# A change to a kernel

A Trainium2 kernel in raw Bass. Each change is traced through the code before it is run; then its result is given, and at the end why.

## The inputs

From the reference program:

~~~python
kernel_name = 'mk_decoder_postln_d1_seqx_r2_1c31dc'
~~~

The reference program's inputs, by name, type and shape:

~~~text
x: float32 [8, 512, 512]
ctx_1024: float32 [8, 512, 512]
L0_attn_qn_w: float32 [512]
L0_attn_qn_b: float32 [512]
L0_attn_q_w: float32 [512, 512]
L0_attn_q_b: float32 [512]
L0_attn_kvn_w: float32 [512]
L0_attn_kvn_b: float32 [512]
L0_attn_kv_w: float32 [512, 1024]
L0_attn_kv_b: float32 [1024]
L0_attn_out_w: float32 [512, 512]
L0_attn_out_b: float32 [512]
L0_attn_ln_w: float32 [32]
L0_attn_ln_b: float32 [32]
L0_attn_rh_w: float32 [512, 1]
L0_attn_rh_b: float32 [1]
L0_xattn_Wq: float32 [512, 512]
L0_xattn_Wk: float32 [512, 512]
L0_xattn_Wv: float32 [512, 512]
L0_ffn_cn_w1: float32 [512, 512]
L0_ffn_cn_b1: float32 [512]
L0_ffn_cn_w2: float32 [512, 256]
L0_ffn_cn_b2: float32 [256]
L0_ffn_cn_w3: float32 [256, 128]
L0_ffn_cn_b3: float32 [128]
L0_ffn_cn_w4: float32 [128, 1]
L0_ffn_cn_b4: float32 [1]
L0_ffn_gc_w1: float32 [512, 256]
L0_ffn_gc_b1: float32 [256]
L0_ffn_gc_w2: float32 [256, 128]
L0_ffn_gc_b2: float32 [128]
L0_ffn_gc_w3: float32 [128, 1]
L0_ffn_gc_b3: float32 [1]
L0_ffn_adaptive_range: float32 [1]
~~~

## The kernel

This version passes the check below. Parts that the changes do not touch are left out, as marked.

~~~python
from contextlib import ExitStack
import numpy as np
import concourse.bass as bass
from concourse import mybir
F32 = mybir.dt.float32
F32R = mybir.dt.float32r
ACT = mybir.ActivationFunctionType
ALU = mybir.AluOpType
AX_X = mybir.AxisListType.X
P = 128
B, S, D = 8, 512, 512
T = S // P
K = D // P
H, HD = 16, 32
G = 4
HG = H // G
GQ = HG * HD
EPS = 1e-5
# ... lines 19 to 40 left out
def rows(dram, b):
    return dram[bass.ds(b, 1)].rearrange("o (t p) d -> p (o t) d", p=P)
class Steps:
    def __init__(self):
        self.base, self.n = 0, 0
# ... lines 46 to 48 left out
    def loop(self, i, per):
        self.start, self.per = self.base + self.n, per
        self.base, self.n = self.start + i * per, 0
    def end(self, passes):
        assert self.n == self.per, (self.n, self.per)
# ... lines 54 to 60 stand in the diff
            return ctx.enter_context(nc.sbuf_tensor("a_" + name, shape, dt))
        def sem(name):
# ... lines 63 to 73 stand in the diff
        norm_wb = sb("norm_wb", [P, 4, K])
        cos = sb("cos", [P, T, HD // 2])
# ... lines 76 to 82 stand in the diff
        shift_x = sb("shift_x", [P, T])
# ... lines 84 to 106 stand in the diff
        raw_kv = probs[:, :, :, :].rearrange("p a b c -> p (a b c)").rearrange(
            "p (k c g n) -> p k c g n", k=K, c=2, g=G)
        raw_q = v[:, :, :, :].rearrange("p a b c -> p (a b c)").rearrange("p (k g n) -> p k g n", k=K, g=G)
        raw_out = raw_kv[:, 0:2].rearrange("p k c g n -> p (k c g n)").rearrange("p (k n) -> p k n", k=K)
        def ps(name):
            return ctx.enter_context(nc.psum_tensor("a_" + name, [P, S], F32))
        bank_max = [ps("max0"), ps("max1"), ps("max2")]
# ... lines 114 to 119 stand in the diff
        x_in, xvar_done, xrstd_done = sem("x_in"), sem("xvar_done"), sem("xrstd_done")
        xshift_done, z_done = sem("xshift_done"), sem("z_done")
        zT_done, zhi_done, zlo_done = sem("zT_done"), sem("zhi_done"), sem("zlo_done")
        qkv_done, qkv_saved = sem("qkv_done"), sem("qkv_saved")
        turned, mean_done, centred, squared = sem("turned"), sem("mean_done"), sem("centred"), sem("squared")
        var_done, n_done = sem("var_done"), sem("n_done")
        nT_done, nThi_done, nTlo_done = sem("nT_done"), sem("nThi_done"), sem("nTlo_done")
        stacked = [sem("stacked%d" % h) for h in range(HG)]
        score_done, max_done, summed = sem("score_done"), sem("max_done"), sem("summed")
        inverted, inverse_done, inverse_saved = sem("inverted"), sem("inverse_done"), sem("inverse_saved")
        maxrow_done, maxrow_saved, maxrow_spread = sem("maxrow_done"), sem("maxrow_saved"), sem("maxrow_spread")
        keyscore_done, exp_done, pv_done = sem("keyscore_done"), sem("exp_done"), sem("pv_done")
        attn_done, attn_high, attnT_done = sem("attn_done"), sem("attn_high"), sem("attnT_done")
        out_done, y_in, y_biased, y_sum, x1_out = sem("out_done"), sem("y_in"), sem("y_biased"), sem("y_sum"), sem("x1_out")
        dve_step, pool_step = sem("dve_step"), sem("pool_step")
        loads_w = [(raw_q[:, k], w["q_w"].rearrange("(k p) (g n) -> p k g n", p=P, n=GQ)[:, k]) for k in range(K)]
        loads_w += [(raw_kv[:, k, c], w["kv_w"].rearrange("(k p) (c g n) -> p k c g n", p=P, c=2, n=GQ)[:, k, c])
                    for k in range(K) for c in range(2)]
        loads = [(norm_wb[:, :, :], w["norm_wb"])]
# ... lines 139 to 148 left out
        def run(eng, unit, steps=None, per=0):
            unit(0, 0, 4, False)
            with eng.Fori(0, B - 2) as b:
                if steps:
                    steps.loop(b, per)
                for g in range(1, G):
                    unit(b, g, 4, True)
                unit(b + 1, 0, 4, True)
            if steps:
                steps.end(B - 2)
            for g in range(1, G):
                unit(B - 2, g, 4, False)
            for g in range(G):
                unit(B - 1, g, G - 1 - g, False)
        @block.sync
        def _(sp):
            def regroup(U, par):
# ... lines 166 to 168 left out
                for h in range(HG):
                    src = slice(h * HD, (h + 1) * HD)
                    for j, c, parts in ((h, 0, (nT_hi, nT_lo, nT_hi)), (HG + h, 1, (nT_hi, nT_hi, nT_lo))):
                        for r, part in enumerate(parts):
                            sp.dma_start(stack[r * HD:(r + 1) * HD, par, j, :].bitcast(F32), part[src, c, :].bitcast(F32)).then_inc(stacked[h], 16)
            def unit(b, g, left, more):
                if g == 0 and counts(b):
                    sp.wait_ge(y_sum, T * b)
                    sp.dma_start(rows(x1, b - 1), y[:, :, :]).then_inc(x1_out, 16)
                if g == 1 and more:
                    sp.wait_ge(zT_done, T * (b + 2))
                    sp.dma_start(z[:, :, :], rows(x, b + 2)).then_inc(x_in, 16)
                if left >= 2:
                    regroup(G * b + g + 2, g % 2)
                if g == 0:
                    if counts(b):
                        sp.wait_ge(x1_out, 16 * b)
                    sp.dma_start(y[:, :, :], rows(x, b)).then_inc(y_in, 16)
            sp.dma_start(z[:, :, :], rows(x, 0)).then_inc(x_in, 16)
            for dst, src in loads:
                sp.dma_start(dst, src).then_inc(load, 16)
            for dst, src in loads_w:
                sp.dma_start(dst, src).then_inc(load_w, 16)
            sp.wait_ge(zT_done, T)
            sp.dma_start(z[:, :, :], rows(x, 1)).then_inc(x_in, 16)
            sp.wait_ge(w_low, 2 * K)
            sp.wait_ge(bias_mm, 1)
            sp.dma_start(raw_out, w["out_w"].rearrange("(k p) n -> p k n", p=P)).then_inc(load_out, 16)
# ... lines 197 to 205 stand in the diff
            nc.gpsimd.memset(ident[:, :], 0.0).then_inc(pool_step, 1)
            pool.wait_ge(pool_step, steps.next())
            nc.gpsimd.affine_select(out=ident[:, :], in_=ident[:, :], compare_op=ALU.not_equal, fill=1.0,
                                    base=0, pattern=[[-1, P]], channel_multiplier=1).then_inc(const_done, 1)
            nc.gpsimd.memset(neg_max[:, :, :], 0.0).then_inc(const_done, 1)
            nc.gpsimd.memset(minus_half[:, :], -0.5).then_inc(pool_step, 1)
            pool.wait_ge(pool_step, steps.next())
            def x_rstd(b):
                pool.wait_ge(xvar_done, b + 1)
                nc.gpsimd.tensor_tensor(rstd_x[:, :], rstd_x[:, :], minus_half[:, 0:T], ALU.pow).then_inc(xrstd_done, 1)
            def rotate(U, s):
# ... lines 217 to 230 left out
                nc.gpsimd.tensor_tensor(nv[:, :, :, 0:HD // 2], a0, a1, ALU.subtract).then_inc(pool_step, 1)
# ... lines 232 to 274 left out
            pool.wait_ge(load, 16 * len(loads))
# ... lines 276 to 286 left out
            for U in range(2):
# ... lines 288 to 290 left out
                    head_norm(U, s)
                if U == 0:
                    x_rstd(1)
# ... lines 294 to 299 stand in the diff
            dve.wait_ge(const_done, 2)
            for half in range(2):
                for h in range(HG):
                    last = nc.vector.tensor_copy(stack[ROW:ROW + HG, half, HG + h, :],
                                                 ident[ROW:ROW + HG, ROW + h:ROW + h + 1].broadcast_to((HG, S)))
            last.then_inc(split_done, 1)
            dve.wait_ge(split_done, 1)
            dve.wait_ge(load, 16 * len(loads))
            def x_stats(b, t):
                if t == 0:
                    dve.wait_ge(x_in, 16 * (b + 1))
# ... lines 311 to 318 left out
                dve.wait_ge(split_done, 1)
# ... lines 320 to 387 left out
            def spread_max(U, par):
                dve.wait_ge(maxrow_saved, 2 * U + 1)
# ... lines 390 to 392 left out
            def invert(U, par):
                dve.wait_ge(summed, T * HG * (U + 1))
# ... lines 395 to 398 left out
                nc.vector.tensor_copy(inverses[:, :, :].rearrange("p t (h i) -> p t h i", h=HG),
                                      sums[:, par].unsqueeze(3).broadcast_to((P, T, HG, HD))).then_inc(inverted, 1)
            def normalise(W):
                dve.wait_ge(pv_done, T * W + T)
                dve.wait_ge(inverse_saved, W + 1)
                nc.vector.tensor_tensor(bank_o[:, :], bank_o[:, :], inverse[:, :], ALU.mult).then_inc(attn_done, 1)
            def attn_low(W, g):
                dve.wait_ge(attn_high, W + 1)
                nc.vector.tensor_tensor(attnT_lo[:, g, :], bank_o[:, :], attnT_hi[:, g, :].bitcast(F32),
                                        ALU.subtract).then_inc(attnT_done, 1)
            def add_out(b, t, bank):
                dve.wait_ge(y_biased, T * b + t + 1)
# ... lines 411 to 419 stand in the diff
                    if left >= 3 and i in SAVE_AFTER[g > 0]:
                        t = SAVE_AFTER[g > 0].index(i)
                        save_qkv(U + 3, (g + 3) % G, t, bank_t[0 if g == 0 else t % 2])
# ... lines 423 to 490 left out
            nc.vector.tensor_tensor(wo_lo[:, :, :], raw_out, wo_hi[:, :, :].bitcast(F32), ALU.subtract).then_inc(w_low, 1)
# ... lines 492 to 496 left out
            spread_max(0, 0)
            for s in range(2):
                turn_low(1, s, bank_t[s])
# ... lines 500 to 506 stand in the diff
                act.wait_ge(xshift_done, b + 1)
                nc.scalar.activation(z[:, t, :], z[:, t, :], ACT.Identity, bias=shift_x[:, t:t + 1],
                                     scale=rstd_x[:, t:t + 1]).then_inc(z_done, 1)
            def z_high(b, t):
                at = slice(t * P, (t + 1) * P)
                act.wait_ge(zT_done, T * b + t + 1)
                if counts(G * T * b):
                    act.wait_ge(qkv_done, G * T * b)
                nc.scalar.activation(zT_hi[:, :, at], bank_exp[t % 2][:, :].rearrange("p (k n) -> p k n", k=K),
                                     ACT.Copy).then_inc(zhi_done, 1)
            def square(U, s):
                c = SIDES[s]
                act.wait_ge(centred, 2 * U + s + 1)
                nc.scalar.activation(turn[:, c, :], n[:, c].rearrange("p n i -> p (n i)"), ACT.Square).then_inc(squared, 1)
            def turn_high(U, s, bank):
# ... lines 522 to 526 left out
                nc.scalar.activation(nT_hi[:, c, :], bank[:, :], ACT.Copy).then_inc(nThi_done, 1)
            def sum_exps(U, par, i):
# ... lines 529 to 532 left out
                nc.scalar.activation(bank_max[i % NB][:, :], bank_max[i % NB][:, :], ACT.Exp,
                                     bias=neg_max[:, t, ROW + h:ROW + h + 1],
                                     accum_out=sums[:, par, t, h:h + 1]).then_inc(summed, 1)
            def save_inverse(U):
# ... lines 537 to 539 left out
                nc.scalar.activation(inverse[:, :], bank_t[0][:, :], ACT.Copy).then_inc(inverse_saved, 1)
            def save_max(U, par):
                act.wait_ge(maxrow_done, U + 1)
                for h in range(2):
                    nc.scalar.activation(stack[ROW:ROW + HG, par, h, :], bank_max[1][ROW:ROW + HG, :],
                                         ACT.Copy).then_inc(maxrow_saved, 1)
# ... lines 546 to 550 left out
                nc.scalar.activation(probs[:, kt % 2, h, :], bank_exp[i % 2][:, :], ACT.Exp).then_inc(exp_done, 1)
            def attn_hi(W, g):
                act.wait_ge(attn_done, W + 1)
# ... lines 554 to 562 stand in the diff
                    for m in within(KS_DONE, i):
                        exps(U, m)
                    if i == ATTN_HIGH_AT and counts(U):
                        attn_hi(U - 1, (g - 1) % G)
# ... lines 567 to 580 left out
            act.wait_ge(load, 16 * len(loads))
# ... lines 582 to 585 left out
            act.wait_ge(load_w, 16 * len(loads_w))
# ... lines 587 to 609 left out
        def _(pe):
            mm = nc.tensor.matmul
# ... lines 612 to 650 left out
            def key_scores(U, par, i):
                kt, h = divmod(i, HG)
                if i < 2:
                    pe.wait_ge(maxrow_saved, 2 * U + i + 1)
# ... lines 655 to 658 left out
                mm(bank_exp[i % 2][:, :], stack[0:ROW + HG, par, HG + h, kt * P:(kt + 1) * P],
                   stack[0:ROW + HG, par, h, :], start=True, stop=True).then_inc(keyscore_done, 1)
            def weigh(U, g, kt):
                pe.wait_ge(exp_done, T * HG * U + HG * (kt + 1))
                if kt == 0 and counts(U):
                    pe.wait_ge(attnT_done, U)
# ... lines 665 to 674 left out
            def project_out(b, t, bank):
                at = slice(t * P, (t + 1) * P)
                for g in range(G):
                    mm(bank[:, :], attnT_hi[:, g, at], wo_hi[:, g, :], start=g == 0, stop=False)
# ... lines 679 to 684 stand in the diff
                one = 1 if g == 0 else 2
                if k == 0:
                    if m == 0 and g == 1:
                        pe.wait_ge(zlo_done, T * (b + 2))
                    if t < one:
                        if t == 1:
                            pe.wait_ge(nTlo_done, 2 * (U + 1) + 2)
                        elif counts(U):
                            pe.wait_ge(inverse_saved, U)
                        else:
                            pe.wait_ge(nTlo_done, 2 * (U + 1) + 1)
# ... lines 696 to 698 left out
            def turn_item(b, g, left, s):
                U = G * b + g
                if left < 3 and s == 0:
                    pe.wait_ge(inverse_saved, U)
                elif left < 3 or g == 0 and s == 1 and not counts(b):
                    pe.wait_ge(nTlo_done, 2 * (U + 1) + s + 1)
                elif g == 0 and s == 1:
                    pe.wait_ge(y_sum, T * b)
# ... lines 707 to 709 left out
            def out_item(b, t):
                U = G * b
                if t == 0:
                    pe.wait_ge(attnT_done, U)
                    pe.wait_ge(nTlo_done, 2 * (U + 1) + 2)
                else:
                    pe.wait_ge(y_sum, T * (b - 1) + t)
# ... lines 717 to 724 left out
            def unit(b, g, left, more):
                U = G * b + g
                for i in range(T * HG):
# ... lines 728 to 730 left out
                    if left >= 3:
                        for m in within(PROJECT_DONE, i):
                            project_item(b, g, m)
                    for m in within(KS_DONE, i):
# ... lines 735 to 740 stand in the diff
                        if left >= 2 and i == TURN_AT[g > 0][s]:
                            turn_item(b, g, left, s)
                    if i == INVERSE_AT:
                        if left >= 2:
                            pe.wait_ge(nTlo_done, 2 * (U + 2) + 1)
                        elif counts(U):
                            pe.wait_ge(inverse_saved, U)
# ... lines 748 to 758 left out
            pe.wait_ge(load, 16 * len(loads))
            pe.wait_ge(load_w, 16 * len(loads_w))
            for g in range(G):
                bank = (bank_max + [bank_o])[g]
                for c in range(3):
                    for k in range(K):
                        src = raw_q[:, k, g, :] if c == 0 else raw_kv[:, k, c - 1, g, :]
# ... lines 766 to 769 left out
            pe.wait_ge(w_low, 2 * K)
            pe.wait_ge(zlo_done, T)
            for g in range(3):
                for t in range(T):
                    if g == 2 and t < 2:
                        pe.wait_ge(nTlo_done, t + 1)
# ... lines 776 to 785 left out
            transpose_max(0)
            for s in range(2):
                pe.wait_ge(qkv_saved, T * 2 + 3 + s)
# ... lines 789 to 800 stand in the diff
    ("pair", "now", 2), ("x_stats", "next", 0), ("kq_out", "now", 1), ("rotate", "now", 2), ("pair", "now", 3),
    ("rotate", "now", 3), ("v", "now", 0), ("x_norm", "next", 0), ("kq_out", "now", 2), ("v", "now", 1),
    ("v_out", "now", 0), ("v_out", "now", 1), ("turn", "next", (0, 0)), ("turn", "next", (0, 1)),
    ("kq_out", "now", 3), ("v", "now", 2), ("v", "now", 3), ("v_out", "now", 2), ("turned", "next", (0, 0)),
    ("scores", "now", 0), ("v_out", "now", 3), ("turned", "next", (0, 1)), ("turn", "next", (0, 2)),
    ("turn", "next", (0, 3)), ("scores", "now", 1), ("mask", "now", 0), ("turned", "next", (0, 2)),
    ("mask", "now", 1), ("scores", "now", 2), ("s_out", "now", 0), ("mask", "now", 2),
    ("turned", "next", (0, 3)), ("turn", "next", (1, 0)), ("turn", "next", (1, 1)), ("scores", "now", 3),
    ("turned", "next", (1, 0)), ("s_out", "now", 1), ("s_out", "now", 2), ("mask", "now", 3),
    ("turned", "next", (1, 1)), ("turn", "next", (1, 2)), ("weigh", "now", 0), ("weigh", "now", 1),
# ... lines 811 to 836 stand in the diff
        v_lo = sb("v_lo", [P, T, D], F32R)
        s_hi = sb("s_hi", [P, T, S], F32R)
        s_lo = sb("s_lo", [P, T, S], F32R)
        def ps(name):
            return ctx.enter_context(nc.psum_tensor("r_" + name, [P, S], F32))
        bank_even, bank_odd = [ps("even0"), ps("even1")], [ps("odd0"), ps("odd1")]
# ... lines 843 to 861 stand in the diff
            ages = {"now": (b, par), "next": (b + 1, 1 - par) if nxt else None}
# ... lines 863 to 873 stand in the diff
                a_batch(do, 2 * i, 0)
                a_batch(do, 2 * i + 1, 1)
            if steps:
                steps.end(B // 2 - 1)
            a_batch(do, B - 2, 0)
            a_batch(do, B - 1, 1, False)
        @block.sync
        def _(sp):
            def load_in(b, par, pairs):
                if counts(16 * pairs):
                    sp.wait_ge(x2_out[par], 16 * pairs)
                sp.dma_start(xn[:, par], rows(x1, b)).then_inc(x_in[par], 16)
                if counts(2 * T * b):
                    sp.wait_ge(t_done, 2 * T * b)
                sp.dma_start(cn[:, :, :], rows(ctx_in, b)).then_inc(c_in, 16)
# ... lines 889 to 900 stand in the diff
                load_in(2 * i + 2, 0, i + 1)
                store(2 * i + 1, 1)
            load_in(B - 1, 1, B // 2 - 1)
            store(B - 2, 0)
            store(B - 1, 1)
            for par in range(2):
                sp.wait_ge(x2_out[par], 16 * (B // 2))
        @block.gpsimd
        def _(pool):
# ... lines 910 to 912 left out
            nc.gpsimd.affine_select(out=ident[:, :], in_=ident[:, :], compare_op=ALU.not_equal, fill=1.0,
                                    base=0, pattern=[[-1, P]], channel_multiplier=1).then_inc(const_done, 1)
            nc.gpsimd.memset(minus_half[:, :], -0.5).then_inc(pool_step, 1)
            pool.wait_ge(pool_step, steps.next())
            def x_rstd(b, par, _):
                pool.wait_ge(xvar_done, b + 1)
                nc.gpsimd.tensor_tensor(rstd[:, :], rstd[:, :], minus_half[:, :], ALU.pow).then_inc(xrstd_done, 1)
            def rotate(b, par, j):
                a = part[:, j % 2]
# ... lines 922 to 928 stand in the diff
            def x_stats(b, par, _):
                dve.wait_ge(x_in[par], 8 * (b - par) + 16)
                for t in range(T):
                    last = nc.vector.bn_stats(stats[:, t, :], xn[:, par, t, :])
# ... lines 933 to 935 left out
                dve.wait_ge(x_in[0], 16)
# ... lines 937 to 941 left out
                nc.vector.tensor_scalar(rstd[:, :], moments[:, :, 1], 1.0, EPS, ALU.mult, ALU.add).then_inc(xvar_done, 1)
            def normalise_x(b, par, _):
                dve.wait_ge(xrstd_done, b + 1)
                for t in range(T):
                    nc.vector.tensor_scalar(xn[:, par, t, :], xn[:, par, t, :], moments[:, t, 0:1], rstd[:, t:t + 1],
                                            ALU.subtract, ALU.mult).then_inc(x_done, 1)
            def turned(b, par, arg):
                m, t = arg
                at = slice(t * P, (t + 1) * P)
                dve.wait_ge(t_hi, 2 * T * b + T * m + t + 1)
                nc.vector.tensor_tensor(inT_lo[:, m, :, at], bank_in[m][t][:, :].rearrange("p (k n) -> p k n", k=K),
# ... lines 953 to 959 stand in the diff
                        dve.wait_ge(s_lo_done, T * b)
                else:
                    dve.wait_ge(kq_lo_done, 4 * b + j - 1)
# ... lines 963 to 965 left out
            def kq_low(b, par, j):
                m, half = divmod(j, 2)
# ... lines 968 to 972 left out
            def v_low(b, par, t):
                dve.wait_ge(v_hi_done, T * b + t + 1)
                nc.vector.tensor_tensor(v_lo[:, t, :], bank_t[t % 2][:, :], v_hi[:, t, :].bitcast(F32),
                                        ALU.subtract).then_inc(v_lo_done, 1)
# ... lines 977 to 985 left out
            def scores_low(b, par, mt):
                n = S - mt * P
                dve.wait_ge(s_hi_done, T * b + mt + 1)
                nc.vector.tensor_tensor(s_lo[:, mt, S - n:S], part[:, mt % 2, 0, 0:n],
                                        s_hi[:, mt, S - n:S].bitcast(F32), ALU.subtract).then_inc(s_lo_done, 1)
# ... lines 991 to 1012 stand in the diff
                m, t = arg
                at = slice(t * P, (t + 1) * P)
                act.wait_ge(t_done, 2 * T * b + T * m + t + 1)
                if t == 0 and counts(b):
                    if m == 0:
                        act.wait_ge(proj_done, 4 * b)
                    else:
                        act.wait_ge(v_done, T * b)
                nc.scalar.activation(inT_hi[:, m, :, at], bank_in[m][t][:, :].rearrange("p (k n) -> p k n", k=K),
                                     ACT.Copy).then_inc(t_hi, 1)
            def kq_high(b, par, j):
                m, half = divmod(j, 2)
# ... lines 1025 to 1030 left out
            def v_high(b, par, t):
                act.wait_ge(v_done, T * b + t + 1)
                if counts(b):
                    act.wait_ge(y_done, T * b)
                nc.scalar.activation(v_hi[:, t, :], bank_t[t % 2][:, :], ACT.Copy).then_inc(v_hi_done, 1)
            def scores_high(b, par, mt):
# ... lines 1037 to 1053 stand in the diff
            def three(bank, a_hi, a_lo, b_hi, b_lo, first, last):
                mm(bank, a_hi, b_hi, start=first, stop=False)
                mm(bank, a_hi, b_lo, start=False, stop=False)
                return mm(bank, a_lo, b_hi, start=False, stop=last)
            def turn(b, par, arg):
                m, t = arg
                if m == 0:
                    pe.wait_ge(x_done, T * b + t + 1)
                elif t == 0:
                    pe.wait_ge(c_in, 16 * (b + 1))
# ... lines 1064 to 1066 left out
                elif t < 2:
                    if counts(b):
                        pe.wait_ge(v_lo_done, T * (b - 1) + t + 3)
                else:
                    pe.wait_ge(t_lo, 2 * T * b + T + t - 1)
                src = xn[:, par, t] if m == 0 else cn[:, t]
# ... lines 1073 to 1075 left out
            def project_pair(b, par, j):
                m, half = divmod(j, 2)
                src = 1 - m
# ... lines 1079 to 1087 left out
            def project_v(b, par, t):
# ... lines 1089 to 1097 left out
            def scores(b, par, mt):
# ... lines 1099 to 1102 left out
                if mt < 2:
                    if counts(b):
                        pe.wait_ge(y_sum, T * b)
# ... lines 1106 to 1111 left out
            def weigh(b, par, t):
                at = slice(t * P, (t + 1) * P)
                pe.wait_ge(s_lo_done, T * b + t + 1)
                if t == 0:
                    pe.wait_ge(v_lo_done, T * (b + 1))
                if t < 2:
                    pe.wait_ge(s_masked, T * b + t + 3)
                else:
                    pe.wait_ge(y_sum, T * b + t - 1)
                for mt in range(t + 1):
                    last = three(bank_s[t % 2][:, :], s_hi[:, mt, at], s_lo[:, mt, at],
# ... lines 1123 to 1130 stand in the diff
    ("first", "new", 0), ("l3", "run", 0), ("scale", "old", 0), ("first_out", "new", 0), ("first_low", "new", 0),
    ("first", "new", 1), ("y_scale", "old", 0), ("y", "old", 0), ("l3_out", "run", 0), ("z", "run", 0),
    ("first", "new", 2), ("y_scale", "old", 1), ("y_scale", "old", 2), ("y_scale", "old", 3), ("y", "old", 1),
# ... lines 1134 to 1154 left out
def coupling_phase(nc, x2, x3, out, w):
    with ExitStack() as ctx:
        def sb(name, shape, dt=F32):
            return ctx.enter_context(nc.sbuf_tensor("f_" + name, shape, dt))
        def sem(name):
            return ctx.enter_context(nc.semaphore("f_" + name))
# ... lines 1161 to 1170 left out
        minus_half = sb("minus_half", [P, T])
        xn, xf = sb("xn", [P, T, D]), sb("xf", [P, T, D])
# ... lines 1173 to 1176 left out
        stats, moments = sb("stats", [P, T, 6]), sb("moments", [P, T, 2])
        rstd, xshift = sb("rstd", [P, T]), sb("xshift", [P, T])
# ... lines 1179 to 1188 left out
        part = sb("part", [P, S])
# ... lines 1190 to 1193 left out
        def ps(name):
            return ctx.enter_context(nc.psum_tensor("f_" + name, [P, S], F32))
        bank_w = [ps("w0"), ps("w1"), ps("w2")]
        bank_2, bank_3, bank_z, bank_g = [ps("l2_0"), ps("l2_1")], ps("l3"), ps("z"), ps("g")
        load, const_done, split_done = sem("load"), sem("const_done"), sem("split_done")
        x_in, x_out, xf_in = sem("x_in"), sem("x_out"), sem("xf_in")
        xvar_done, xrstd_done, x_done = sem("xvar_done"), sem("xrstd_done"), sem("x_done")
# ... lines 1201 to 1214 left out
        loads = [(raw1, w["cn_w1"].rearrange("(k p) n -> p k n", p=P)),
# ... lines 1216 to 1296 left out
        def _(dve):
# ... lines 1298 to 1325 left out
            def turned(b, par, t):
# ... lines 1327 to 1441 left out
            def split_weights():
                dve.wait_ge(load, 16 * len(loads))
                for k in range(K):
                    split(w1_hi[:, k, :], w1_lo[:, k, :], raw1[:, k, :])
                for k in (1, 2):
                    nc.vector.tensor_scalar(raw1[:, k, :], raw1[:, k, :], -1.0, None, ALU.mult).then_inc(dve_step, 1)
                    dve.wait_ge(dve_step, steps.next())
                    split(w1_hi[:, K + k - 1, :], w1_lo[:, K + k - 1, :], raw1[:, k, :])
                split(w2_hi[:, :, :].rearrange("p k n -> p (k n)"), w2_lo[:, :, :].rearrange("p k n -> p (k n)"), raw2)
                split(w3_hi[:, :, :].rearrange("p k n -> p (k n)"), w3_lo[:, :, :].rearrange("p k n -> p (k n)"), raw3[:, 0:2 * D3])
                split(w4_hi[:, :], w4_lo[:, :], w4[:, 0:1].broadcast_to((P, P)))
                for dst, src, factor in ((0, 0, 0.5), (1, 1, 0.5), (2, 2, 0.3), (3, 2, 0.7)):
                    last = nc.vector.tensor_scalar(derived[:, dst:dst + 1], given[:, src:src + 1], factor, None, ALU.mult)
                last.then_inc(split_done, 1)
                dve.wait_ge(split_done, 1)
# ... lines 1457 to 1461 left out
        def _(act):
# ... lines 1463 to 1467 left out
            def turned(b, par, t):
# ... lines 1469 to 1552 left out
        def _(pe):
            mm = nc.tensor.matmul
# ... lines 1555 to 1632 left out
            def scales(b, par, _):
                in_registers(pe, CYCLES * (b + 1))
                pe.wait_ge(split_done, 1)
                pe.wait_ge(coupled, CYCLES * (b + 1))
                for t in range(T):
                    for a, src in enumerate((alpha, beta)):
                        last = nc.tensor.transpose(bank_z[:, (2 * t + a) * 32:(2 * t + a + 1) * 32],
                                                   src[0:32, t * P:(t + 1) * P], ident[0:32, 0:32])
                last.then_inc(scale_t, 1)
            pe.wait_ge(const_done, 1)
# ... lines 1643 to 1651 stand in the diff
    mel = np.append(np.arange(HD // 2 - 1, dtype=f) * f(f(top) * (f(1) / f(HD // 2 - 1))), f(top))
    hertz = np.power(10.0, (mel / f(2595.0)).astype(np.float64)).astype(f) - f(1)
    angle = np.arange(S, dtype=f)[:, None] * (f(200.0) * hertz / f(1000.0))[None, :]
# ... lines 1655 to 1669 left out
def kernel(**inputs):
# ... lines 1671 to 1674 left out
    def dram(name, a):
        arrays[name] = np.ascontiguousarray(a)
        return nc.dram_tensor(name, arrays[name].shape, mybir.dt.from_np(arrays[name].dtype), kind="ExternalInput").ap()
# ... lines 1678 to 1681 left out
    x, ctx_in = dram("x", np.asarray(inputs["x"])), dram("ctx_1024", np.asarray(inputs["ctx_1024"]))
    attn = given("L0_attn_", "q_w q_b kv_w kv_b out_w out_b rh_w rh_b")
    attn["norm_wb"] = dram("norm_wb", by_partition("L0_attn_", "qn_w kvn_w qn_b kvn_b").reshape(P, 4, K))
    for n in ("ln_w", "ln_b"):
        attn[n] = dram("head_" + n, np.asarray(inputs["L0_attn_" + n]).reshape(HD // 2, 2).T.reshape(HD))
    attn["cos"], attn["sin"] = (dram(n, a) for n, a in zip(("cos", "sin"), rotary_tables()))
    xattn = given("L0_xattn_", "Wq Wk Wv")
    xattn["turns"], xattn["decay"] = dram("turns", xpos_tables()), dram("decay", decay_table())
    ffn = given("L0_ffn_", "cn_w1 cn_w2 cn_w3 cn_w4 cn_b4 gc_w1 gc_w2 gc_w3 gc_b3 adaptive_range")
    ffn["biases"] = dram("ffn_biases", by_partition("L0_ffn_", "cn_b1 cn_b2 cn_b3 gc_b1 gc_b2"))
    x1 = nc.dram_tensor("x1", (B, S, D), F32, kind="Internal").ap()
    x2 = nc.dram_tensor("x2", (B, S, D), F32, kind="Internal").ap()
# ... lines 1694 to 1696 left out
~~~

## The check

Each version is built for the chip and then run in the instruction-level simulator with its race detector on. The run must end, and the outputs must be finite and agree with the reference within bounds. A version can fail by a data race, a semaphore race, a deadlock, NaN or inf, wrong values, a read of memory that it has not written, or a refusal by the build. The simulator fills memory that was never written with NaN and refuses most reads of bytes that still belong to an earlier tile.

## Change 1, to the kernel above

~~~diff
--- before.py
+++ after.py
@@ -54,7 +54,41 @@
         self.base, self.n = self.start + passes * self.per, 0
 def within(done, i):
     return range(done[i - 1] if i else 0, done[i])
-def attention_phase(nc, x, x1, w):
+ROOM_W, ROOM_Z, ROOM_STACK = 48 * 1024, 48 * 1024, 32 * 1024
+class Retention:
+    def __init__(self, nc, ctx):
+        def sem(name):
+            return ctx.enter_context(nc.semaphore("r_" + name))
+        with ExitStack() as room:
+            def sb(name, shape, dt=F32):
+                return room.enter_context(nc.sbuf_tensor("r_" + name, shape, dt))
+            self.part = sb("part", [P, 2, 4, S])
+            self.xn = sb("xn", [P, 2, T, D])
+            self.cn = sb("cn", [P, T, D])
+            self.stats = sb("stats", [P, T, 6])
+            self.moments = sb("moments", [P, T, 2])
+            self.rstd = sb("rstd", [P, T])
+            self.decay = sb("decay", [P, S])
+            self.turn0 = sb("turn0", [P, 2, S])
+            sb("rest_w", [P, (ROOM_W - 46 * 1024 - 160) // 4])
+            self.w_hi = sb("w_hi", [P, 3, K, D], F32R)
+            self.w_lo = sb("w_lo", [P, 3, K, D], F32R)
+            self.inT_hi = sb("inT_hi", [P, 2, K, S], F32R)
+            self.inT_lo = sb("inT_lo", [P, 2, K, S], F32R)
+        self.load_w, self.w_high, self.w_low = sem("load_w"), sem("w_high"), sem("w_low")
+        self.x_in, self.c_in = [sem("x_in0"), sem("x_in1")], sem("c_in")
+        self.xvar_done, self.xrstd_done, self.x_done = sem("xvar_done"), sem("xrstd_done"), sem("x_done")
+        self.x_step = sem("x_step")
+        self.raw = [self.part[:, i].rearrange("p a (b n) -> p (a b) n", n=S) for i in range(2)] + [self.xn[:, 1]]
+    def split_part(self, m, half):
+        if m < 2:
+            at = slice(half * D // 2, (half + 1) * D // 2)
+            return self.raw[m][:, :, half:D:2], self.w_hi[:, m, :, at], self.w_lo[:, m, :, at]
+        at = slice(half * K // 2, (half + 1) * K // 2)
+        return self.raw[m][:, at, :], self.w_hi[:, m, at, :], self.w_lo[:, m, at, :]
+SPLITS = ((0, 0), (0, 1), (2, 0), (2, 1), (1, 0), (1, 1))
+SPLIT_AT, OUT_PART_AT, R_STATS_AT, R_NORM_AT = (3, 5, 8, 10, 12, 14), (2, 6, 8, 11), 2, 9
+def attention_phase(nc, x, x1, w, ctx_in, w_next, ret):
     ctx = ExitStack()
     with ctx:
         def sb(name, shape, dt=F32):
@@ -63,11 +97,21 @@
             return ctx.enter_context(nc.semaphore("a_" + name))
         w_hi = sb("w_hi", [P, K, G, 3 * GQ], F32R)
         w_lo = sb("w_lo", [P, K, G, 3 * GQ], F32R)
+        zT_hi = sb("zT_hi", [P, K, S], F32R)
+        zT_lo = sb("zT_lo", [P, K, S], F32R)
+        z = sb("z", [P, T, D])
+        qk = sb("qk", [P, T, 2 * HG, HD])
+        turn = sb("turn", [P, 2, T * HG * HD])
+        n = sb("n", [P, 2, T * HG, HD])
+        nT_hi = sb("nT_hi", [P, 2, S], F32R)
+        nT_lo = sb("nT_lo", [P, 2, S], F32R)
+        scratch = sb("scratch", [P, D])
+        rh_w = sb("rh_w", [P, D])
+        stack = sb("stack", [P, 2, 2 * HG, S], F32R)
         wo_hi = sb("wo_hi", [P, K, D], F32R)
         wo_lo = sb("wo_lo", [P, K, D], F32R)
         qkv_bias = sb("qkv_bias", [P, G, 3 * GQ])
         out_bias = sb("out_bias", [P, D])
-        rh_w = sb("rh_w", [P, D])
         rh_b = sb("rh_b", [P, 1])
         head_w = sb("head_w", [P, HD])
         head_b = sb("head_b", [P, HD])
@@ -76,7 +120,6 @@
         sin = sb("sin", [P, T, HD // 2])
         ident = sb("ident", [P, P])
         minus_half = sb("minus_half", [P, T * HG])
-        z = sb("z", [P, T, D])
         stats = sb("stats", [P, T, 6])
         moments = sb("moments", [P, T, 2])
         rstd_x = sb("rstd_x", [P, T])
@@ -84,23 +127,14 @@
         per_step = sb("per_step", [P, T])
         eps_next = sb("eps_next", [P, T])
         eps_now = sb("eps_now", [P, T])
-        zT_hi = sb("zT_hi", [P, K, S], F32R)
-        zT_lo = sb("zT_lo", [P, K, S], F32R)
-        qk = sb("qk", [P, T, 2 * HG, HD])
         v = sb("v", [P, G, T, GQ])
-        turn = sb("turn", [P, 2, T * HG * HD])
-        n = sb("n", [P, 2, T * HG, HD])
         mean = sb("mean", [P, 2, T * HG])
         rstd = sb("rstd", [P, 2, T * HG])
-        nT_hi = sb("nT_hi", [P, 2, S], F32R)
-        nT_lo = sb("nT_lo", [P, 2, S], F32R)
-        stack = sb("stack", [P, 2, 2 * HG, S], F32R)
         neg_max = sb("neg_max", [P, T, ROW + HG])
         probs = sb("probs", [P, 2, HG, S])
         sums = sb("sums", [P, 2, T, HG])
         inverses = sb("inverses", [P, T, GQ])
         inverse = sb("inverse", [P, S])
-        scratch = sb("scratch", [P, D])
         attnT_hi = sb("attnT_hi", [P, G, S], F32R)
         attnT_lo = sb("attnT_lo", [P, G, S], F32R)
         y = sb("y", [P, T, D])
@@ -114,6 +148,7 @@
         bank_exp = [ps("exp0"), ps("exp1")]
         bank_o = ps("o")
         bank_t = [ps("t0"), ps("t1")]
+        bank_last = bank_max + bank_t[1:]
         load, load_w, load_out = sem("load"), sem("load_w"), sem("load_out")
         const_done, bias_mm, w_high, w_low = sem("const_done"), sem("bias_mm"), sem("w_high"), sem("w_low")
         out_high, split_done = sem("out_high"), sem("split_done")
@@ -197,9 +232,15 @@
             regroup(0, 0)
             regroup(1, 1)
             run(sp, unit)
-            sp.wait_ge(y_sum, T * B)
-            sp.dma_start(rows(x1, B - 1), y[:, :, :]).then_inc(x1_out, 16)
-            sp.wait_ge(x1_out, 16 * B)
+            sp.wait_ge(qkv_done, T * G * B)
+            for m in (0, 2, 1):
+                sp.dma_start(ret.raw[m], w_next[("Wk", "Wq", "Wv")[m]].rearrange("(k p) n -> p k n", p=P)).then_inc(ret.load_w, 16)
+            sp.dma_start(ret.xn[:, 0], rows(x1, 0)).then_inc(ret.x_in[0], 16)
+            sp.dma_start(ret.cn[:, :, :], rows(ctx_in, 0)).then_inc(ret.c_in, 16)
+            for t in range(T):
+                sp.wait_ge(y_sum, T * (B - 1) + t + 1)
+                sp.dma_start(x1[B - 1, t * P:(t + 1) * P, :], y[:, t, :]).then_inc(x1_out, 16)
+            sp.wait_ge(x1_out, 16 * (B - 1) + 16 * T)
         @block.gpsimd
         def _(pool):
             steps = Steps()
@@ -294,6 +335,8 @@
                 for s in range(2):
                     rotate(U + 1, s)
             run(pool, unit, steps, POOL_STEPS)
+            pool.wait_ge(ret.xvar_done, 1)
+            nc.gpsimd.tensor_tensor(ret.rstd[:, :], ret.rstd[:, :], minus_half[:, 0:T], ALU.pow).then_inc(ret.xrstd_done, 1)
         @block.vector
         def _(dve):
             steps = Steps()
@@ -411,9 +454,35 @@
                 dve.wait_ge(out_done, T * b + t + 1)
                 nc.vector.tensor_tensor(y[:, t, :], bank[:, :], y[:, t, :],
                                         ALU.add).then_inc(y_sum, 1)
+            def next_lower(m, half):
+                raw, hi, lo = ret.split_part(m, half)
+                dve.wait_ge(ret.w_high, SPLITS.index((m, half)) + 1)
+                nc.vector.tensor_tensor(lo, raw, hi.bitcast(F32), ALU.subtract).then_inc(ret.w_low, 1)
+            def next_stats():
+                dve.wait_ge(ret.x_in[0], 16)
+                for t in range(T):
+                    last = nc.vector.bn_stats(ret.stats[:, t, :], ret.xn[:, 0, t, :])
+                last.then_inc(ret.x_step, 1)
+                dve.wait_ge(ret.x_step, 1)
+                for t in range(T):
+                    last = nc.vector.bn_aggr(ret.moments[:, t, :], ret.stats[:, t, :])
+                last.then_inc(ret.x_step, 1)
+                dve.wait_ge(ret.x_step, 2)
+                nc.vector.tensor_scalar(ret.rstd[:, :], ret.moments[:, :, 1], 1.0, EPS, ALU.mult, ALU.add).then_inc(ret.xvar_done, 1)
+            def next_norm():
+                dve.wait_ge(ret.xrstd_done, 1)
+                for t in range(T):
+                    nc.vector.tensor_scalar(ret.xn[:, 0, t, :], ret.xn[:, 0, t, :], ret.moments[:, t, 0:1], ret.rstd[:, t:t + 1],
+                                            ALU.subtract, ALU.mult).then_inc(ret.x_done, 1)
             def unit(b, g, left, more):
                 U = G * b + g
                 for i in range(T * HG):
+                    if left == 0 and i == R_STATS_AT:
+                        next_stats()
+                    if left == 0 and i == R_NORM_AT:
+                        next_norm()
+                    if left == 0 and i in SPLIT_AT:
+                        next_lower(*SPLITS[SPLIT_AT.index(i)])
                     if left >= 1:
                         for m in within(QS_DONE, i):
                             row_max(U + 1, m)
@@ -500,7 +569,7 @@
             run(dve, unit, steps, DVE_STEPS)
             attn_low(G * B - 1, G - 1)
             for t in range(T):
-                add_out(B - 1, t, bank_t[t % 2])
+                add_out(B - 1, t, bank_last[t])
         @block.scalar
         def _(act):
             def x_norm(b, t):
@@ -554,9 +623,15 @@
                 if g == 0 and counts(W):
                     act.wait_ge(out_done, W)
                 nc.scalar.activation(attnT_hi[:, g, :], bank_o[:, :], ACT.Copy).then_inc(attn_high, 1)
+            def next_higher(m, half):
+                raw, hi, lo = ret.split_part(m, half)
+                act.wait_ge(ret.load_w, 16 * 3)
+                nc.scalar.activation(hi, raw, ACT.Copy).then_inc(ret.w_high, 1)
             def unit(b, g, left, more):
                 U = G * b + g
                 for i in range(T * HG):
+                    if left == 0 and i in SPLIT_AT:
+                        next_higher(*SPLITS[SPLIT_AT.index(i)])
                     if left >= 1 and i >= 1:
                         for m in within(QS_DONE, i - 1):
                             sum_exps(U + 1, (g + 1) % 2, m)
@@ -679,6 +754,14 @@
                     mm(bank[:, :], attnT_hi[:, g, at], wo_lo[:, g, :], start=False, stop=False)
                     last = mm(bank[:, :], attnT_lo[:, g, at], wo_hi[:, g, :], start=False, stop=g == G - 1)
                 last.then_inc(out_done, 1)
+            def project_out_part(t, groups):
+                at = slice(t * P, (t + 1) * P)
+                for g in groups:
+                    mm(bank_last[t][:, :], attnT_hi[:, g, at], wo_hi[:, g, :], start=g == 0, stop=False)
+                    mm(bank_last[t][:, :], attnT_hi[:, g, at], wo_lo[:, g, :], start=False, stop=False)
+                    last = mm(bank_last[t][:, :], attnT_lo[:, g, at], wo_hi[:, g, :], start=False, stop=g == G - 1)
+                if G - 1 in groups:
+                    last.then_inc(out_done, 1)
             def project_item(b, g, m):
                 U = G * b + g
                 t, k = divmod(m, K)
@@ -735,6 +818,14 @@
                         key_scores(U, g % 2, m)
                     if i in WEIGH_AT:
                         weigh(U, g, WEIGH_AT.index(i))
+                    if left == 0 and i in OUT_PART_AT:
+                        t = OUT_PART_AT.index(i)
+                        if t == 0:
+                            pe.wait_ge(attnT_done, U)
+                            pe.wait_ge(summed, T * HG * (U + 1))
+                            pe.wait_ge(maxrow_saved, 2 * (U + 1))
+                            pe.wait_ge(nTlo_done, 2 * (U + 1))
+                        project_out_part(t, range(G - 1))
                     if i == MAX_AT and left >= 1:
                         transpose_max(U + 1)
                     for s in range(2):
@@ -789,12 +880,8 @@
                 turn_heads(1, s, bank_t[s])
             run(pe, unit)
             pe.wait_ge(attnT_done, G * B)
-            pe.wait_ge(nTlo_done, 2 * G * B)
-            pe.wait_ge(inverse_saved, G * B)
             for t in range(T):
-                if t >= 2:
-                    pe.wait_ge(y_sum, T * (B - 1) + t - 1)
-                project_out(B - 1, t, bank_t[t % 2])
+                project_out_part(t, (G - 1,))
 R_DVE_STEPS = 4
 R_STAGES = [
     ("pair", "now", 0), ("rotate", "now", 0), ("pair", "now", 1), ("rotate", "now", 1), ("kq_out", "now", 0),
@@ -811,26 +898,18 @@
     ("turned", "next", (1, 2)), ("add", "now", 0), ("s_out", "now", 3), ("add", "now", 1),
     ("turn", "next", (1, 3)), ("weigh", "now", 2), ("turned", "next", (1, 3)), ("weigh", "now", 3),
     ("add", "now", 2), ("add", "now", 3)]
-def retention_phase(nc, x1, ctx_in, x2, w):
+def retention_phase(nc, x1, ctx_in, x2, w, ret):
     with ExitStack() as ctx:
         def sb(name, shape, dt=F32):
             return ctx.enter_context(nc.sbuf_tensor("r_" + name, shape, dt))
         def sem(name):
             return ctx.enter_context(nc.semaphore("r_" + name))
-        w_hi = sb("w_hi", [P, 3, K, D], F32R)
-        w_lo = sb("w_lo", [P, 3, K, D], F32R)
-        turns = sb("turns", [P, 4, 2, S])
-        decay = sb("decay", [P, S])
+        sb("room", [P, (ROOM_W + ROOM_Z + ROOM_STACK) // 4])
+        part, xn, cn, stats, moments, rstd = ret.part, ret.xn, ret.cn, ret.stats, ret.moments, ret.rstd
+        w_hi, w_lo, inT_hi, inT_lo = ret.w_hi, ret.w_lo, ret.inT_hi, ret.inT_lo
+        decay, turns = ret.decay, [ret.turn0] + [sb("turn%d" % i, [P, 2, S]) for i in range(1, 4)]
         ident = sb("ident", [P, P])
         minus_half = sb("minus_half", [P, T])
-        xn = sb("xn", [P, 2, T, D])
-        cn = sb("cn", [P, T, D])
-        stats = sb("stats", [P, T, 6])
-        moments = sb("moments", [P, T, 2])
-        rstd = sb("rstd", [P, T])
-        inT_hi = sb("inT_hi", [P, 2, K, S], F32R)
-        inT_lo = sb("inT_lo", [P, 2, K, S], F32R)
-        part = sb("part", [P, 2, 4, S])
         kq_hi = sb("kq_hi", [P, 2, K, S], F32R)
         kq_lo = sb("kq_lo", [P, 2, K, S], F32R)
         v_hi = sb("v_hi", [P, T, D], F32R)
@@ -843,19 +922,17 @@
         bank_t = [ps("t0"), ps("t1")]
         bank_s = [ps("s0"), ps("s1")]
         bank_in = [[bank_even[0], bank_odd[0], bank_even[1], bank_odd[1]], bank_t * 2]
-        load, load_w, const_done, split_done = sem("load"), sem("load_w"), sem("const_done"), sem("split_done")
-        x_in, c_in = [sem("x_in0"), sem("x_in1")], sem("c_in")
-        xvar_done, xrstd_done, x_done = sem("xvar_done"), sem("xrstd_done"), sem("x_done")
+        load, const_done = sem("load"), sem("const_done")
+        x_in, c_in = ret.x_in, ret.c_in
+        xvar_done, xrstd_done, x_done = ret.xvar_done, ret.xrstd_done, ret.x_done
         t_done, t_hi, t_lo = sem("t_done"), sem("t_hi"), sem("t_lo")
         proj_done, products, turned_kq = sem("proj_done"), sem("products"), sem("turned_kq")
         kq_hi_done, kq_lo_done = sem("kq_hi_done"), sem("kq_lo_done")
-        w_high, v_done, v_hi_done, v_lo_done = sem("w_high"), sem("v_done"), sem("v_hi_done"), sem("v_lo_done")
+        v_done, v_hi_done, v_lo_done = sem("v_done"), sem("v_hi_done"), sem("v_lo_done")
         s_done, s_masked, s_hi_done, s_lo_done = sem("s_done"), sem("s_masked"), sem("s_hi_done"), sem("s_lo_done")
         y_done, y_sum, x2_out = sem("y_done"), sem("y_sum"), [sem("x2_out0"), sem("x2_out1")]
         dve_step, pool_step = sem("dve_step"), sem("pool_step")
-        raw = [part[:, i].rearrange("p a (b n) -> p (a b) n", n=S) for i in range(2)] + [xn[:, 1]]
-        loads_w = [(raw[m], w[("Wk", "Wq", "Wv")[m]].rearrange("(k p) n -> p k n", p=P)) for m in (0, 2, 1)]
-        loads = [(turns[:, i], w["turns"][i].rearrange("(j p) s -> p j s", p=P)) for i in range(4)]
+        loads = [(turns[i][:, :, :], w["turns"][i].rearrange("(j p) s -> p j s", p=P)) for i in range(4)]
         loads += [(decay[:, :], w["decay"])]
         block = ctx.enter_context(nc.Block())
         def a_batch(do, b, par, nxt=True):
@@ -863,11 +940,10 @@
             for name, age, arg in R_STAGES:
                 if ages[age] is not None and name in do:
                     do[name](*ages[age], arg)
-        def run(eng, do, split_weights, steps=None, per=0):
+        def run(eng, do, steps=None, per=0):
             for name, age, arg in R_STAGES:
-                if age == "next" and name in do:
+                if name in ("turn", "turned") and name in do:
                     do[name](0, 0, arg)
-            split_weights()
             with eng.Fori(0, B // 2 - 1) as i:
                 if steps:
                     steps.loop(i, per)
@@ -889,12 +965,8 @@
             def store(b, par):
                 sp.wait_ge(y_sum, T * b + T)
                 sp.dma_start(rows(x2, b), xn[:, par]).then_inc(x2_out[par], 16)
-            load_in(0, 0, 0)
-            for dst, src in loads_w:
-                sp.dma_start(dst, src).then_inc(load_w, 16)
             for dst, src in loads:
                 sp.dma_start(dst, src).then_inc(load, 16)
-            sp.wait_ge(split_done, 1)
             with sp.Fori(0, B // 2 - 1) as i:
                 load_in(2 * i + 1, 1, i)
                 store(2 * i, 0)
@@ -922,7 +994,7 @@
                 pool.wait_ge(products, 4 * b + j + 1)
                 nc.gpsimd.tensor_tensor(a[:, 0], a[:, 0], a[:, 1], ALU.subtract)
                 nc.gpsimd.tensor_tensor(a[:, 2], a[:, 2], a[:, 3], ALU.add).then_inc(turned_kq, 1)
-            run(pool, {"x_stats": x_rstd, "rotate": rotate}, lambda: None)
+            run(pool, {"x_stats": x_rstd, "rotate": rotate})
         @block.vector
         def _(dve):
             steps = Steps()
@@ -953,7 +1025,7 @@
                                         inT_hi[:, m, :, at].bitcast(F32), ALU.subtract).then_inc(t_lo, 1)
             def multiply(b, par, j):
                 m, half = divmod(j, 2)
-                a, c, s = part[:, half], turns[:, 2 * m, half], turns[:, 2 * m + 1, half]
+                a, c, s = part[:, half], turns[2 * m][:, half], turns[2 * m + 1][:, half]
                 dve.wait_ge(proj_done, 4 * b + j + 1)
                 if j == 0:
                     if counts(b):
@@ -991,22 +1063,10 @@
             def add_out(b, par, t):
                 dve.wait_ge(y_done, T * b + t + 1)
                 nc.vector.tensor_tensor(xn[:, par, t, :], bank_s[t % 2][:, :], xn[:, par, t, :], ALU.add).then_inc(y_sum, 1)
-            def split_weights():
-                for m in (0, 2, 1):
-                    dve.wait_ge(w_high, 1 + (0, 2, 1).index(m))
-                    if m < 2:
-                        for half in range(2):
-                            at = slice(half * D // 2, (half + 1) * D // 2)
-                            last = nc.vector.tensor_tensor(w_lo[:, m, :, at], raw[m][:, :, half:D:2],
-                                                           w_hi[:, m, :, at].bitcast(F32), ALU.subtract)
-                    else:
-                        last = nc.vector.tensor_tensor(w_lo[:, m, :, :], raw[m], w_hi[:, m, :, :].bitcast(F32), ALU.subtract)
-                last.then_inc(split_done, 1)
-                dve.wait_ge(split_done, 1)
-                dve.wait_ge(load, 16 * len(loads))
             do = {"x_stats": x_stats, "x_norm": normalise_x, "turned": turned, "rotate": multiply, "kq_out": kq_low,
                   "v_out": v_low, "mask": mask_scores, "s_out": scores_low, "add": add_out}
-            run(dve, do, split_weights, steps, R_DVE_STEPS)
+            dve.wait_ge(load, 16 * len(loads))
+            run(dve, do, steps, R_DVE_STEPS)
         @block.scalar
         def _(act):
             def turned(b, par, arg):
@@ -1037,17 +1097,7 @@
                 n = S - mt * P
                 act.wait_ge(s_masked, T * b + mt + 1)
                 nc.scalar.activation(s_hi[:, mt, S - n:S], part[:, mt % 2, 0, 0:n], ACT.Copy).then_inc(s_hi_done, 1)
-            def split_weights():
-                act.wait_ge(load_w, 16 * len(loads_w))
-                for m in (0, 2, 1):
-                    if m < 2:
-                        for half in range(2):
-                            at = slice(half * D // 2, (half + 1) * D // 2)
-                            last = nc.scalar.activation(w_hi[:, m, :, at], raw[m][:, :, half:D:2], ACT.Copy)
-                    else:
-                        last = nc.scalar.activation(w_hi[:, m, :, :], raw[m], ACT.Copy)
-                    last.then_inc(w_high, 1)
-            run(act, {"turned": turned, "kq_out": kq_high, "v_out": v_high, "s_out": scores_high}, split_weights)
+            run(act, {"turned": turned, "kq_out": kq_high, "v_out": v_high, "s_out": scores_high})
         @block.tensor
         def _(pe):
             mm = nc.tensor.matmul
@@ -1123,8 +1173,8 @@
                                  v_hi[:, mt, :], v_lo[:, mt, :], mt == 0, mt == t)
                 last.then_inc(y_done, 1)
             pe.wait_ge(const_done, 1)
-            run(pe, {"pair": project_pair, "v": project_v, "turn": turn, "scores": scores, "weigh": weigh},
-                lambda: pe.wait_ge(split_done, 1))
+            pe.wait_ge(ret.w_low, len(SPLITS))
+            run(pe, {"pair": project_pair, "v": project_v, "turn": turn, "scores": scores, "weigh": weigh})
 D2, D3 = 256, 128
 CYCLES = 3
 STAGES = [
@@ -1643,9 +1693,11 @@
             run_all({"transpose": transpose, "first": first, "second": second, "gate": gate,
                      "l2": l2, "l3": l3, "z": z, "scale": scales}, lambda: pe.wait_ge(split_done, 1))
 def decoder_layer(nc, x, ctx_in, x1, x2, out, attn, xattn, ffn):
-    attention_phase(nc, x, x1, attn)
-    retention_phase(nc, x1, ctx_in, x2, xattn)
-    coupling_phase(nc, x2, x1, out, ffn)
+    with ExitStack() as ctx:
+        ret = Retention(nc, ctx)
+        attention_phase(nc, x, x1, attn, ctx_in, xattn, ret)
+        retention_phase(nc, x1, ctx_in, x2, xattn, ret)
+        coupling_phase(nc, x2, x1, out, ffn)
 def rotary_tables():
     f = np.float32
     top = 2595.0 * np.log10(1.0 + 4000.0 / 200.0)
~~~

### Trace

1. The hunks in order.
- `Retention` allocates `r_part` to `r_inT_lo` in a scope `room` that closes at once, plus semaphores `load_w`, `w_high`, `w_low`, `x_in`, `c_in`, `xvar_done`, `xrstd_done`, `x_done`, `x_step`.
- Attention tensors are reordered: `zT_hi` to `rh_w`, then `stack`, follow `w_lo`.
- `bank_last = bank_max + bank_t[1:]`.
- SP tail: wait `qkv_done >= T*G*B`, five loads into `ret`, four stores of `x1[B-1]`.
- Pool tail: `pow` on `ret.rstd`.
- DVE: `next_lower`, `next_stats`, `next_norm` in the last unit; `add_out` reads `bank_last[t]`.
- ACT: `next_higher`.
- PE: `project_out_part` in the last unit and the tail; three tail waits removed.
- Retention: `room` placeholder, tensors and semaphores from `ret`, `split_weights` and the first `load_in` removed, PE waits on `ret.w_low`.
- `decoder_layer` builds `ret`.

2. Layout in bytes per partition, assuming each scope starts at the same base.
- Retention: `part` 0-16K, `xn` 16-32K, `cn` 32-40K, `stats` 96, `moments` 32, `rstd` 16, `decay` 2K, `turn0` 4K, `rest_w` 1888. The sum is 46K + 144 + 1888 = 48K - 16. The constant 160 against 144 fits `rstd` being rounded to 32 bytes.
- Then `w_hi` 48-72K, `w_lo` 72-96K, `inT_hi` and `inT_lo` 96-128K. Total 128K = `room`.
- Attention: `w_hi` and `w_lo` are 4*4*384*4 = 24K each, 0-48K. `zT_hi` 48-56K, `zT_lo` 56-64K, `z` 64-72K, `qk` 72-76K, `turn` 76-80K, `n` 80-84K, `nT_hi` 84-88K, `nT_lo` 88-92K, `scratch` 92-94K, `rh_w` 94-96K, `stack` 96-128K.
- So raw, `xn`, `cn` and the statistics overlay `a_w_hi`/`a_w_lo`. `ret.w_hi` overlays `zT` and `z`. `ret.w_lo` overlays `qk` to `rh_w`.
- No tensor is added in attention. Retention grows by about 2K. How the builder treats a handle used after its scope closes lies outside the printed lines.

3. Do the SP loads overwrite `a_w_hi`/`a_w_lo` while PE reads them? The readers are the qkv projections. `z_high` waits `qkv_done >= G*T*b` before overwriting `zT_hi` for batch b, so there are 16 increments per batch and 128 in all. `sp.wait_ge(qkv_done, T * G * B)` is 128, the last projection, issued in unit U=28 (`left` 3). The Trainium skill, TensorE page, states matmuls finish in program order, so all weight readers are complete. Reachable and sufficient.

4. `rows(x1, 0)` is read by SP. It was stored in unit (1,0), and `sp.wait_ge(x1_out, 16 * b)` in the same unit follows. Ordered by the completion semaphore. In the tail `x1_out` stands at 112 before four stores; the only wait is 112 + 64 = 176, the full count. `ret.load_w` is waited only at 48, its full count for three DMAs.

5. Statistics chain in U=31. At i=2 `next_stats` waits `x_in[0] >= 16`, which carries the `qkv_done` order to `stats`, `moments`, `rstd` at 40K. `x_step` 1 and 2 guard the same-engine reads. Pool runs `pow` after its loop, with `minus_half[:, 0:T]` written at start. DVE at i=9 waits `xrstd_done >= 1`. Could Pool's loop need DVE work after i=9 of U=31? Pool's rotate and head norm work ahead on units U+2, and no unit 33 exists; its unit body is left out. No cycle shows.

6. ACT writes `ret.w_hi` over `zT_hi`, `zT_lo`, `z`. `act.wait_ge(ret.load_w, 48)` follows the DMAs, which follow `qkv_done >= 128`. PE's reads of `zT` end there. PE's transposes of `z` precede those matmuls, and ACT's and DVE's writes of `zT` were waited on through `zlo_done`. The last DMA into `z` was awaited by `x_stats`. Closed by the `load_w` wait.

7. DVE writes `ret.w_lo` over 72-96K: m=0 is 72-80K (`qk`, `turn`), m=2 is 88-96K (`nT_lo`, `scratch`, `rh_w`), m=1 is 80-88K (`n`, `nT_hi`). Its only explicit wait is `ret.w_high`. Who last touched those bytes?
- `nT_hi`/`nT_lo`: the regroup DMAs for U=31, issued in SP unit 29. ACT in unit 30 runs `sum_exps(31)` on scores of unit 31, whose matmuls need `stack` and hence `stacked[h]` for all four heads. ACT's `w_high` increment comes later, so the DMA reads are ordered before it, provided the score lines wait on `stacked`; those lines are left out.
- `qk`, `turn`, `n`: Pool, ACT and PE accesses for unit 31 feed `n_done`, `nT_done`, `nT`, the regroup and the scores, the same chain.
- `scratch`, `rh_w`: their users are in left-out lines. `rh_w` with `per_step` and `eps_next` points to the per-batch statistics, finished before `zT` for batch 7.
The suspicion finds a chain for every visible access.

8. Waits at the split slots. ACT at i=3 needs `load_w`. SP reaches the loads after unit (7,1) regroup and needs nothing from U=31. DVE at slot i waits for ACT's slot i; ACT's earlier `exps` need PE key scores. PE's `weigh` at kt=0 waits `attnT_done >= 31`, from DVE `attn_low(30)`, after ACT `attn_hi(30)`, after DVE `normalise(30)`. PE at i=2 also waits `attnT_done >= 31`. A cycle needs ACT, before slot 3 or before `attn_hi`, to need an exp whose matmul PE issues after i=2, while `attn_hi` or `attn_low` is still pending. `ATTN_HIGH_AT`, `KS_DONE` and the DVE positions are left out, so this cannot be run with numbers.

9. PSUM in U=31. `bank_max[0..2]`: last read by ACT `sum_exps` (`summed >= 16*32`), `save_max` (`maxrow_saved >= 64`); DVE `row_max` precedes each exp. `spread_max(31)` waits `maxrow_saved >= 63`; its source is left out, and PE's key scores plausibly wait `maxrow_spread`. `bank_t[1]`: `turn_low(31, 1)` is covered by `nTlo_done >= 64`. The inverse uses `bank_t[0]`, which is not in `bank_last`, so dropping the `inverse_saved` wait is safe. Four distinct banks remove the need for the `y_sum` wait. With `left == 0` no scores or `transpose_max` write `bank_max`.

10. Accumulation. Each bank gets `start=True` at g=0; g=3 follows in the tail without start. The Trainium skill, PSUM page, states the clearing covers only the bank holding the output, and intervening starts hit `bank_exp`, `bank_o`, `bank_t[0]`. `attnT_done >= 31` covers groups 0-2, `>= 32` group 3. `out_done` goes 29 to 32, matching `add_out`'s `T*b+t+1`.

11. Retention start. Counts after attention: `x_in[0]` 16, `c_in` 16, `xvar_done` 1, `xrstd_done` 1, `x_done` 4, as the old prologue left them. `turns[0]` and `decay` load over dead weights, guarded by `load` for DVE. SP now loads `xn[:, 1]` without `split_done`; the last raw read happened in the attention block, and the same block boundary already separates the phases' reused SBUF. `R_DVE_STEPS = 4` per loop pass is unchanged; the skipped prologue `x_stats` only shifts the base. `w_low >= 6` matches six increments.

12. Weighing. No fault is established. The riskiest new access is `next_lower` writing `ret.w_lo` over `nT_hi`, `nT_lo` and `scratch`, closed by `dve.wait_ge(ret.w_high, ...)` through ACT's earlier exps. A race there, the step 8 cycle, or a refusal of the aliased handles remain possible. The forecast is a pass.

Verdict before the run: it passes the check (chance of passing: 62 in 100).

### Result

The version passed the check. It also gave the right result on a Trainium2 chip.

## Why change 1 passed

A near version read memory that it had not written, or went out of bounds:

~~~text
RuntimeError: Attempt to read data for sbuf tensor r_turn1 (id: 63) accessed memory that's potentially conflicting with
  - r_inT_lo (line 64, 
~~~

From that version to this one:

~~~diff
--- before.py
+++ after.py
@@ -71,5 +71,5 @@
             self.decay = sb("decay", [P, S])
             self.turn0 = sb("turn0", [P, 2, S])
-            sb("rest_w", [P, (ROOM_W - 46 * 1024) // 4 - T * 9])
+            sb("rest_w", [P, (ROOM_W - 46 * 1024 - 160) // 4])
             self.w_hi = sb("w_hi", [P, 3, K, D], F32R)
             self.w_lo = sb("w_lo", [P, 3, K, D], F32R)
~~~

`Retention` places its tensors in a scope that closes at once, and `retention_phase` shields them only with `sb("room", [P, (ROOM_W + ROOM_Z + ROOM_STACK) // 4])`, which is 128 KiB. `turn1` is allocated next. The deciding rule comes from the code: `r_inT_lo`, the last `Retention` tensor, must end at or below 128 KiB, so the block before `w_hi` must not exceed 48 KiB.

`part`, `xn`, `cn`, `decay` and `turn0` take 46 KiB. `stats`, `moments` and `rstd` take 96 + 32 + 16 = 144 bytes. The near version subtracted exactly that, `T * 9` = 36 words, so `rest_w` had 1904 bytes. The message shows that `r_inT_lo` still overlapped `r_turn1`. The likely reason is that the allocator rounds the 16-byte `rstd` up to 32 bytes. This rounding is inferred from the message and the constant 160. `turned` writes the tail of `inT_lo` after the table load, and `multiply` then likely made the refused read of `turns[1]`.

The line `sb("rest_w", [P, (ROOM_W - 46 * 1024 - 160) // 4])` gives 1888 bytes. Then 46 KiB + 160 + 1888 = 48 KiB and the end is 128 KiB. On a chip the overlap would likely corrupt the start of the table (not run).

The trace in hindsight. Step 5 puts `rotate` on U+2, while the Pool prologue's `rotate(U + 1, s)` already reaches unit 2 and so points to U+3 in the loop; its conclusion is unchanged. Step 2 decided it: it summed 46K + 144 + 1888, explained 160 by rounding of `rstd`, and matched 128K to `room`. It did not name `turn1` as the tensor hit by an overrun, and step 12 ranked `next_lower` above the layout, where the near version failed. Step 2 guessed the rounding and the common base. Steps 5, 7, 8 and 9 rested on left-out lines, and step 11 on the block boundary. The result settles that the aliased handles build and that the step 8 cycle did not occur; the race detector reported nothing on `ret.w_lo`.

To carry over. When tensors from a closed scope are protected by a placeholder of fixed size, add up the layout in bytes with each small tensor rounded as the allocator likely rounds it. Check that the last aliased tensor ends before the first tensor allocated after the placeholder.
